# A change to a kernel

A Trainium2 kernel in raw Bass. Each change is traced through the code before it is run; then its result is given, and at the end why.

## The inputs

The reference program's inputs, by name, type and shape:

~~~text
x: float32 [4, 512, 512]
ctx_512: float32 [4, 512, 128]
mask_SxS2_bk1: bool [512, 512]
mask_BxS2_bf0: bool [4, 512]
L0_xattn_Wq: float32 [128, 128]
L0_xattn_bq: float32 [128]
L0_xattn_Wk: float32 [128, 128]
L0_xattn_bk: float32 [128]
L0_ffn_router_w: float32 [512, 8]
L0_ffn_gate_up_w: float32 [8, 512, 512]
L0_ffn_down_w: float32 [8, 256, 512]
L0_ffn_shared_gate_w: float32 [512, 256]
L0_ffn_shared_up_w: float32 [512, 256]
L0_ffn_shared_down_w: float32 [256, 512]
~~~

## The kernel

This version passes the check below. Parts that the changes do not touch are left out, as marked.

~~~python
import numpy as np
import concourse.bass as bass
from concourse import mybir
from contextlib import ExitStack
P = 128
B, S, D, H = 4, 512, 512, 128
T = B * S
TILES = T // P
RT = S // P
KC = D // P
E, K, I = 8, 2, 256
IC = I // P
SHARED = 0
CH = 2
ROUTED = (K * T + E * (P - 1)) // P
JOBS = TILES + ROUTED
EPS = 1e-5
SCALING = float(H) ** -0.5
BIG = 3e38
MASKED = -1e30
SCRATCH = 2048
XS = 4
X2S = 6
TS = 3
LAG = 2
AHEAD = 2
ROW = D + E
CHUNKS = 3 * (E + 1)
EARLY = 3 * (E - 1)
NC = K * TILES
BOUNDS = (0, 2, 3, 5, 7, 9, 11, 13, 14, 15, 16, 17, 18, 19, 20, 21, 21)
BIAS = 8
CAREFUL = 8
READY = EARLY + 1
LAST = CHUNKS - 3
PARTS = ((0, 8), (8, 16), (16, 24), (24, 28), (28, NC))
FIRST = TILES - LAG
def build(nc, x, ctx, mask, kpad, wq, bq, wk, bk, router_w, gate_up_w, down_w, sg_w, su_w, sd_w, out):
    f32r = mybir.dt.float32r
    f32, bf16, f16, i32, u8 = mybir.dt.float32, mybir.dt.bfloat16, mybir.dt.float16, mybir.dt.int32, mybir.dt.uint8
    ALU, ACT, X = mybir.AluOpType, mybir.ActivationFunctionType, mybir.AxisListType.X
    x_t = x.rearrange("b (r p) d -> (b r) p d", p=P)
    out_t = out.rearrange("(t p) d -> t p d", p=P)
    xn_dram = nc.dram_tensor("xn_rows", (T, ROW), f32, kind="Internal").ap()
    xn_t = xn_dram.rearrange("(t p) d -> t p d", p=P)
    stack = ExitStack()
    with stack:
        def sem(name):
            return stack.enter_context(nc.semaphore(name))
        def sems(name, n=XS):
            return [sem(f"{name}{i}") for i in range(n)]
        top_of = [(nc.sbuf_base + 31) // 32 * 32]
        size = {f32: 4, f32r: 4, bf16: 2, f16: 2, i32: 4, u8: 1}
        def at(offset, name, shape, dt=f32):
            return nc.alloc_sbuf_tensor_at(name, shape, dt, offset=offset, align_bytes=32)
        def new(name, shape, dt=f32):
            offset = top_of[0]
            top_of[0] = (offset + int(np.prod(shape[1:])) * size[dt] + 31) // 32 * 32
            assert top_of[0] <= nc.sbuf_usable_end
            return at(offset, name, shape, dt)
        def here():
            return top_of[0]
        gu_hi_at = here()
        gu_hi = new("gu_hi", [P, E + 1, KC, 2 * I], f32r)
        dn_hi_at = here()
        dn_hi = new("dn_hi", [P, E + 1, IC, D], f32r)
        gu_lo_at = here()
        gu_lo = new("gu_lo", [P, E + 1, KC, 2 * I], bf16)
        dn_lo_at = here()
        dn_lo = new("dn_lo", [P, E + 1, IC, D], bf16)
        ctx_in = at(gu_hi_at + 6 * 8192, "ctx_in", [P, TILES, H])
        qkT = at(gu_hi_at + 7 * 8192, "qkT", [P, 2 * T])
        ctxT = at(dn_hi_at + 6 * 4096, "ctxT", [P, 2, S])
        mask_pen = at(dn_hi_at + 7 * 4096, "mask_pen", [P, RT, S], bf16)
        kpad_pen = at(dn_hi_at + 8 * 4096, "kpad_pen", [P, B, S], bf16)
        mask_in = at(gu_lo_at + 6 * 4096, "mask_in", [P, RT, S], u8)
        kpad_in = at(gu_lo_at + 6 * 4096 + 2048, "kpad_in", [P, B, S], u8)
        xn = at(gu_lo_at + 7 * 4096, "xn", [P, XS, D])
        wqk = at(dn_lo_at + 6 * 2048, "wqk", [P, 2, H])
        wqkT = at(dn_lo_at + 6 * 2048 + 1024, "wqkT", [P, 2, H])
        pen = at(dn_lo_at + 7 * 2048, "pen", [P, XS, S], bf16)
        pen1 = at(gu_lo_at + 6 * 4096, "pen1", [P, RT, S], bf16)
        x_hi_at = here()
        x_hi = new("x_hi", [P, TS, KC, P], f32r)
        x_lo_at = here()
        x_lo = new("x_lo", [P, TS, KC, P], f32r)
        x_bf_at = here()
        x_bf = new("x_bf", [P, TS, KC, P], bf16)
        h = new("h", [P, 2, I])
        h_hi = new("h_hi", [P, 2, IC, P], f32r)
        h_lo = new("h_lo", [P, 2, IC, P], f32r)
        h_bf = new("h_bf", [P, 2, IC, P], bf16)
        stage = new("stage", [P, 3, CH, D])
        x2_at = here()
        x2 = new("x2", [P, X2S, D])
        xin_at = here()
        xin = new("xin", [P, XS, D])
        new("xg_end", [P, XS * E])
        y = at(x2_at, "y", [P, XS, D])
        xg = at(xin_at, "xg", [P, XS, ROW])
        arena = [x2_at + XS * D * 4]
        def old(name, shape, dt=f32):
            offset = arena[0]
            arena[0] = (offset + int(np.prod(shape[1:])) * size[dt] + 31) // 32 * 32
            assert arena[0] <= xin_at + XS * D * 4
            return at(offset, name, shape, dt)
        oh = old("oh", [P, K, TILES * E])
        eq_at = arena[0]
        eq = old("eq", [P, TILES, E])
        lgs = old("lgs", [P, TILES, E])
        both = at(eq_at, "both", [P, K, TILES * E])
        both2_at = arena[0]
        both2 = old("both2", [P, K, TILES * E])
        hole = at(both2_at, "hole", [P, ROUTED])
        as_large = at(both2_at, "as_large", [P, 2, E, E])
        place = old("place", [P, TILES, E])
        other = at(arena[0], "other", [P, XS - 1, ROUTED])
        larger = at(arena[0], "larger", [P, 2, E, E])
        cmp = old("cmp", [P, E, TILES])
        ecmp = at(x2_at + XS * D * 4, "ecmp", [P, ROUTED, E], bf16)
        G = old("G", [P, ROUTED, NC], f16)
        R = old("R", [P, ROUTED, NC], f16)
        OB = [at(gu_hi_at + 8 * 8192 + 2 * P * first, f"OB{first}", [P, P, end - first], f16) for first, end in PARTS]
        rows_wide = at(x_hi_at + 2048, "rows_wide", [P, P, NC // 4], f16)
        jobs_wide = at(dn_hi_at + 8 * 4096, "jobs_wide", [P, ROUTED, NC], f16)
        ident = new("ident", [P, P])
        ones = new("ones", [P, P], bf16)
# ... lines 128 to 139 left out
        efl = new("efl", [P, ROUTED])
        ohs = at(x_bf_at + 1024, "ohs", [P, (TILES + 2) * E], bf16)
        p8 = at(x_bf_at + 1024 + 288, "p8", [P, TILES, E])
        top = new("top", [P, K, TILES])
        best = new("best", [P, TILES])
# ... lines 145 to 171 left out
        spent = new("spent", [P, 1])
        zeros = at(x2_at + (X2S - 1) * D * 4, "zeros", [P, D])
        qT = qkT[:, 0:T]
        kT = qkT[:, T:2 * T]
        bank = [stack.enter_context(nc.psum_tensor(f"bank{i}", [P, 512], f32)) for i in range(8)]
# ... lines 177 to 184 left out
        def ps_g(n):
            return bank[0] if n >= TILES - 1 and n % 2 else bank[4]
        def ps_y(n):
            return bank[1] if n >= FIRST - 1 and n % 2 else bank[6]
        def pen_of(t):
            return pen1[:, t % RT, :] if t // RT == 1 else pen[:, t % XS, :]
        def ps_hT(n):
            return bank[7] if n == TILES - 1 else bank[5]
        def rows_T(n):
            src = ps_xT[n % 2 if n >= TILES else 0]
            return src[:].rearrange("p (k t) -> p k t", k=KC)
        ld_w, ld_b, ld_ctx0, ld_ctx1, ld_ctx, ld_mask, ld_rw = (
            sem("ld_w"), sem("ld_b"), sem("ld_ctx0"), sem("ld_ctx1"), sem("ld_ctx"), sem("ld_mask"), sem("ld_rw"))
        ld_x, ld_st, st_xn, st_y = sems("ld_x"), sems("ld_st", 3), sems("st_xn"), sems("st_y", X2S)
        gt_xg, add_y = sems("gt_xg"), sems("add_y")
        st_trash, st_p8 = sem("st_trash"), sem("st_p8")
        c_ident, c_half, c_table, zero_s = sem("c_ident"), sem("c_half"), sem("c_table"), sem("zero_s")
        hi_s, lo_s, lolast_s, rwhi_s, rwlo_s = sem("hi_s"), sem("lo_s"), sem("lolast_s"), sem("rwhi_s"), sem("rwlo_s")
        bq_ready, wT_ps, wT_ready, ctxT_ps, ctxT_ready, proj_ps, proj_ready = (
            sem("bq_ready"), sem("wT_ps"), sem("wT_ready"), sem("ctxT_ps"), sem("ctxT_ready"), sem("proj_ps"),
            sem("proj_ready"))
        pen_ready, pens_s, pen_s = sem("pen_ready"), sem("pens_s"), sem("pen_s")
        score_ps, raw_s, max_s, nbias_s, exp_s, rinv_s, x2_s = (
            sem("score_ps"), sem("raw_s"), sem("max_s"), sem("nbias_s"), sem("exp_s"), sem("rinv_s"), sem("x2_s"))
        bn1_s, bn2_s, mv1_s, mv2_s, ve_s, rstd_s, nrstd_s, nmr_s, xn_s = (
            sem("bn1_s"), sem("bn2_s"), sem("mv1_s"), sem("mv2_s"), sem("ve_s"), sem("rstd_s"), sem("nrstd_s"), sem("nmr_s"), sem("xn_s"))
        xT_ps, xhi_s, xbf_s, xlo_s, logit_ps = (
            sem("xT_ps"), sem("xhi_s"), sem("xbf_s"), sem("xlo_s"), sem("logit_ps"))
        g_ps, act_s, sm_s, h_s, hT_ps, hhi_s, hbf_s, hlo_s, y_ps, y_s = (
            sem("g_ps"), sem("act_s"), sem("sm_s"), sem("h_s"), sem("hT_ps"), sem("hhi_s"), sem("hbf_s"), sem("hlo_s"),
            sem("y_ps"), sem("y_s"))
        lgs_s, pexp_s, p8_s, oh_s, ohs_s, rank_ps, G_s, R_s, OB_s, map_ps, wide_s, expert_s, row_s, table_s, scatter_s, need_s = (
            sem("lgs_s"), sem("pexp_s"), sem("p8_s"), sem("oh_s"), sem("ohs_s"), sem("rank_ps"), sem("G_s"), sem("R_s"),
            sem("OB_s"), sem("map_ps"), sem("wide_s"), sem("expert_s"), sem("row_s"), sem("table_s"), sem("scatter_s"), sem("need_s"))
        pool_step, dve_step, ylast_s = sem("pool_step"), sem("dve_step"), sem("ylast_s")
        block = stack.enter_context(nc.Block())
        gu_src = gate_up_w.rearrange("e (k p) f -> e p k f", p=P)
        dn_src = down_w.rearrange("e (k p) d -> e p k d", p=P)
        def third(pair, c):
            place, i = c // 3, c % 3
            return pair[0][:, place, CH * i:CH * (i + 1), :] if i < 2 else pair[1][:, place]
        def chunks(s):
            return range(BOUNDS[s], BOUNDS[s + 1])
        def stored_xn(t):
            return 16 * (t // XS + 1)
        def stored_y(t):
            return 16 * (t // X2S + 1)
        @block.sync
        def _(sp):
            ctx_rows = ctx.rearrange("b (r p) h -> p (b r) h", p=P)
            sp.dma_start(wqk[:, 0, :], wq).then_inc(ld_w, 16)
            sp.dma_start(wqk[:, 1, :], wk).then_inc(ld_w, 16)
            sp.dma_start(ctx_in[:, 0:RT], ctx_rows[:, 0:RT]).then_inc(ld_ctx0, 16)
            for t in range(AHEAD):
                sp.dma_start(xin[:, t, :], x_t[t]).then_inc(ld_x[t], 16)
            for i in range(2):
                for half, w in enumerate((sg_w, su_w)):
                    sp.dma_start(stage[:, i, :, half * I:(half + 1) * I],
                                 w.rearrange("(k p) f -> p k f", p=P)[:, CH * i:CH * (i + 1), :]).then_inc(ld_st[i], 16)
            sp.dma_start(ctx_in[:, RT:2 * RT], ctx_rows[:, RT:2 * RT]).then_inc(ld_ctx1, 16)
            for t in range(AHEAD, XS):
                sp.dma_start(xin[:, t, :], x_t[t]).then_inc(ld_x[t], 16)
            sp.dma_start(rw[:], router_w.rearrange("(k p) e -> p k e", p=P)).then_inc(ld_rw, 16)
            sp.dma_start(stage[:, 2], sd_w.rearrange("(k p) d -> p k d", p=P)).then_inc(ld_st[2], 16)
            sp.dma_start(ctx_in[:, 2 * RT:], ctx_rows[:, 2 * RT:]).then_inc(ld_ctx, 16)
            def weights(c):
                expert, i = c // 3 - 1, c % 3
                sp.wait_ge(lo_s, c - 2)
                src = gu_src[expert, :, CH * i:CH * (i + 1), :] if i < 2 else dn_src[expert]
                sp.dma_start(stage[:, i], src).then_inc(ld_st[i], 16)
            def x_load(t):
                sp.wait_ge(x2_s, t - XS + 1)
                sp.dma_start(xin[:, t % XS, :], x_t[t]).then_inc(ld_x[t % XS], 16)
            def xn_store(t):
                sp.wait_ge(xn_s, t + 1)
                sp.dma_start(xn_t[t][:, 0:D], xn[:, t % XS, :]).then_inc(st_xn[t % XS], 16)
            def y_store(t):
                sp.wait_ge(y_s, t + 1)
                sp.dma_start(out_t[t], x2[:, t % X2S, :]).then_inc(st_y[t % X2S], 16)
            for s in range(TILES):
                if s + XS < TILES:
                    x_load(s + XS)
                for c in chunks(s)[0:1]:
                    weights(c + 3)
                if 0 <= s - LAG - 1 < TILES - LAG - 2:
                    y_store(s - LAG - 1)
                for c in chunks(s)[1:]:
                    weights(c + 3)
                xn_store(s)
# ... lines 274 to 281 left out
        def _(pool):
            steps = [0]
            def then(ins):
                steps[0] += 1
                ins.then_inc(pool_step, 1)
                pool.wait_ge(pool_step, steps[0])
            g = nc.gpsimd
            def iota(dst, pattern, base_, mult):
                return g.iota(dst, pattern=pattern, base=base_, channel_multiplier=mult,
                              allow_small_or_imprecise_dtypes=True)
            then(g.memset(ident[:], 0.0))
# ... lines 293 to 310 left out
            g.affine_select(out=triangle[:], in_=triangle[:], compare_op=ALU.is_gt, fill=0.0, base=0,
                            pattern=[[1, P]], channel_multiplier=-1).then_inc(c_table, 1)
            def inv_std(r, first, end, number):
                g.tensor_scalar(ve[:, r, first:end], mv[:, r, first:end, 1], EPS, None, ALU.add).then_inc(ve_s, 1)
                pool.wait_ge(ve_s, number)
                g.tensor_tensor(rstd[:, r, first:end], ve[:, r, first:end], mhalf[:, first:end], ALU.pow).then_inc(rstd_s, 1)
            def negated_std(t):
                r = (t - AHEAD) % XS
                g.tensor_scalar(nrstd[:, r:r + 1], rstd[:, r, 1:2], -1.0, None, ALU.mult).then_inc(nrstd_s, 1)
            def first_inv_std(t):
                pool.wait_ge(mv1_s, t + 1)
                inv_std((t - AHEAD) % XS, 1, 2, t + 1)
            def pair_inv_std(s):
                if s + AHEAD < TILES:
                    pool.wait_ge(mv1_s, s + AHEAD + 1)
                pool.wait_ge(mv2_s, s + 1)
                inv_std(s % XS, 0, 2 if s + AHEAD < TILES else 1, s + AHEAD + 1)
                pool.wait_ge(rstd_s, s + AHEAD + 1)
                if s < TILES - 1:
                    g.tensor_scalar(nmr[:, s % XS:s % XS + 1], mv[:, s % XS, 0, 0:1], rstd[:, s % XS, 0:1], -1.0,
                                    ALU.mult, ALU.mult).then_inc(nmr_s, 1)
                if BIAS <= s + AHEAD < TILES:
                    negated_std(s + AHEAD)
            def penalty(t):
                pool.wait_ge(max_s, t - XS + 1)
                g.tensor_tensor(pen[:, t % XS, :], mask_pen[:, t % RT, :], kpad_pen[:, t // RT, :],
                                ALU.add).then_inc(pen_s, 1)
            def low_part(c):
                pool.wait_ge(hi_s, c + 1)
                g.tensor_tensor(third((gu_lo, dn_lo), c), stage[:, c % 3], third((gu_hi, dn_hi), c).bitcast(f32),
                                ALU.subtract).then_inc(lo_s, 1)
            first_inv_std(0)
            low_part(0)
            first_inv_std(1)
            def clear_spare_rows():
                g.memset(zeros[:], 0.0).then_inc(zero_s, 1)
                pool.wait_ge(zero_s, 1)
                g.dma_start(out_t[TILES:TILES + XS].rearrange("r p d -> p r d"),
                            zeros[:].unsqueeze(1).to_broadcast([P, XS, D])).then_inc(st_trash, 16)
            def late_low(c):
                if c % 3 < 2:
                    t = TILES - XS + c % 3
                    pool.wait_ge(st_xn[t % XS], stored_xn(t))
                    pool.wait_ge(xT_ps, t + 1)
                else:
                    pool.wait_ge(max_s, TILES)
                low_part(c)
            for s in range(TILES):
                if s == TILES - 1:
                    late_low(EARLY)
                if s == 0:
                    pair_inv_std(s)
                    pool.wait_ge(pens_s, 2)
                    low_part(1)
                    clear_spare_rows()
                elif s == 1:
                    pair_inv_std(s)
                    pool.wait_ge(rwhi_s, 1)
                    g.tensor_tensor(rw_lo[:], rw[:], rw_hi[:].bitcast(f32), ALU.subtract).then_inc(rwlo_s, 1)
                    low_part(2)
                else:
                    if s + 2 in range(2 * RT, TILES):
                        penalty(s + 2)
                    for c in chunks(s)[0:1]:
                        low_part(c)
                    pair_inv_std(s)
                    for c in chunks(s)[1:]:
                        low_part(c)
            pool.wait_ge(pexp_s, TILES)
            g.tensor_scalar(p8[:], pexp[:], BIG, 1.0, ALU.min, ALU.add).then_inc(p8_s, 1)
            def gather(n):
                r = n % XS
                if n < TILES + XS:
                    pool.wait_ge(table_s, 1)
                else:
                    pool.wait_ge(h_s, n - XS + 1)
                g.indirect_dma_start(
                    out=xg[:, r, :], out_offset=None, in_=xn_dram,
                    in_offset=bass.IndirectOffsetOnAxis(ap=jgather[:, n - TILES:n - TILES + 1], axis=0),
                    bounds_check=T - 1).then_inc(gt_xg[r], 16)
            def needed(n, d):
                return pool.value_load(jneed[0:1, d - 1, n - TILES:n - TILES + 1], min_val=16,
                                       max_val=16 * (ROUTED // XS + 1))
            def scatter(n):
                r, turn = n % XS, (n - TILES) // XS
                first = n < TILES + 2 * XS - 1
                if n == TILES + 2 * XS - 1:
                    pool.wait_ge(need_s, XS - 1)
                need = [] if first else [needed(n, d) for d in range(1, XS)]
                pool.wait_ge(y_s, n + 1)
                if n == JOBS - 1:
                    pool.wait_ge(ylast_s, 1)
                for d in range(1, XS):
                    if not first:
                        pool.wait_ge(add_y[(n - d) % XS], need[d - 1])
                    elif n - d >= TILES:
                        pool.wait_ge(add_y[(n - d) % XS], 16 * ((n - d - TILES) // XS + 1))
                g.indirect_dma_start(
                    out=out, out_offset=bass.IndirectOffsetOnAxis(ap=jscatter[:, n - TILES:n - TILES + 1], axis=0),
                    in_=y[:, r, :], in_offset=None, bounds_check=T + XS * P - 1, compute_op=ALU.add).then_inc(add_y[r], 16)
            for t in range(TILES - XS, TILES):
                pool.wait_ge(st_xn[t % XS], stored_xn(t))
# ... lines 413 to 429 left out
        def _(act):
            a = nc.scalar
            act.dma_start(bqk[:, 0:1], bq.rearrange("(p o) -> p o", o=1)).then_inc(ld_b, 16)
            act.dma_start(bqk[:, 1:2], bk.rearrange("(p o) -> p o", o=1)).then_inc(ld_b, 16)
            act.dma_start(mask_in[:], mask.rearrange("(r p) s -> p r s", p=P)).then_inc(ld_mask, 16)
            act.dma_start(kpad_in[:].rearrange("p b s -> p (b s)"),
                          kpad.rearrange("b s -> (b s)").partition_broadcast(P)).then_inc(ld_mask, 16)
            def ctx_copy(b):
                act.wait_ge(ctxT_ps, b + 1)
                if b >= 2:
                    act.wait_ge(proj_ps, 2 * (b - 1))
                a.copy(ctxT[:, b % 2, :], ps_ctxT[b][:]).then_inc(ctxT_ready, 1)
            def projection(b, w):
                act.wait_ge(proj_ps, 2 * b + w + 1)
                a.activation((qT, kT)[w][:, b * S:(b + 1) * S], ps_proj[b][w][:], ACT.Identity, bias=bqk[:, w:w + 1],
                             scale=SCALING if w == 0 else 1.0).then_inc(proj_ready, 1)
            def expo(s):
                if s >= BIAS:
                    act.wait_ge(nrstd_s, s + 1 - BIAS)
                    act.wait_ge(max_s, s + 1)
                    a.mul(nbias[:, s % XS:s % XS + 1], rowmax[:, s % XS:s % XS + 1],
                          nrstd[:, (s - AHEAD) % XS:(s - AHEAD) % XS + 1]).then_inc(nbias_s, 1)
                act.wait_ge(nbias_s, s + 1)
                a.activation(ps_score[s % 2][:], ps_score[s % 2][:], ACT.Exp, bias=nbias[:, s % XS:s % XS + 1],
                             scale=rstd[:, (s - AHEAD) % XS, 1:2], accum_out=rowsum[:, s % XS:s % XS + 1]).then_inc(exp_s, 1)
            def high_part(c):
                act.wait_ge(ld_st[c % 3], 16 * (c // 3 + (2 if c % 3 < 2 else 1)))
                a.copy(third((gu_hi, dn_hi), c), stage[:, c % 3]).then_inc(hi_s, 1)
            def half_tanh(n):
                act.wait_ge(g_ps, n + 1)
                if n >= 2:
                    act.wait_ge(hT_ps, n - 1)
                a.activation(h[:, n % 2, :], ps_g(n)[:, 0:I], ACT.Tanh, scale=0.5).then_inc(act_s, 1)
            def x_high(n):
                act.wait_ge(xT_ps, n + 1)
                if n >= TS:
                    act.wait_ge(g_ps, n - TS + 1)
                    act.wait_ge(logit_ps, min(n - TS + 1, TILES))
                a.copy(x_hi[:, n % TS], rows_T(n)).then_inc(xhi_s, 1)
                a.copy(x_bf[:, n % TS], rows_T(n)).then_inc(xbf_s, 1)
            def h_high(n):
                act.wait_ge(hT_ps, n + 1)
                if n >= 2:
                    act.wait_ge(y_ps, n - 1)
                bank_ = ps_hT(n)[:, 0:I].rearrange("p (c t) -> p c t", c=IC)
                a.copy(h_hi[:, n % 2], bank_).then_inc(hhi_s, 1)
                a.copy(h_bf[:, n % 2], bank_).then_inc(hbf_s, 1)
            def chosen_exp(t):
                act.wait_ge(logit_ps, t + 1)
                a.activation(pexp[:, t, :], ps_logit[:, E * t:E * (t + 1)], ACT.Exp, scale=-1.0).then_inc(pexp_s, 1)
            def normal(s):
                act.wait_ge(nmr_s, s + 1)
                if s >= XS:
                    act.wait_ge(st_xn[s % XS], stored_xn(s - XS))
                    act.wait_ge(xT_ps, s - XS + 1)
                a.activation(xn[:, s % XS, :], x2[:, s % X2S, :], ACT.Identity, bias=nmr[:, s % XS:s % XS + 1],
                             scale=rstd[:, s % XS, 0:1]).then_inc(xn_s, 1)
            act.wait_ge(wT_ps, 1)
            a.copy(wqkT[:].rearrange("p w o -> p (w o)"), ps_wT[:, 0:2 * H]).then_inc(wT_ready, 1)
            ctx_copy(0)
            act.wait_ge(ld_b, 32)
            a.mul(bqk[:, 0:1], bqk[:, 0:1], SCALING).then_inc(bq_ready, 1)
            act.wait_ge(bq_ready, 1)
            projection(0, 0)
            projection(0, 1)
            high_part(0)
            def late_high(c):
                if c % 3 < 2:
                    act.wait_ge(score_ps, TILES)
                else:
                    act.wait_ge(pen_s, TILES - 2 * RT)
                high_part(c)
            for s in range(TILES):
                j = s - LAG
                expo(s)
                if s == 0:
                    high_part(1)
                    ctx_copy(1)
                    projection(1, 0)
                else:
                    normal(s - 1)
                if s in (5, 6):
                    projection(2, s - 5)
                if s in (9, 10):
                    projection(3, s - 9)
                if s == 1:
                    projection(1, 1)
                    act.wait_ge(ld_rw, 16)
                    a.copy(rw_hi[:], rw[:]).then_inc(rwhi_s, 1)
                    x_high(0)
                    high_part(2)
                if j >= 0:
                    if s == 2:
                        high_part(3)
                    half_tanh(j)
                    if s != 2:
                        for c in chunks(s)[0:1]:
                            high_part(c)
                    x_high(s - 1)
                    if s < TILES - 1:
                        h_high(j)
                        chosen_exp(j)
                    for c in chunks(s)[1:]:
                        high_part(c)
                    if s in (3, 7):
                        ctx_copy(2 if s == 3 else 3)
                if s == TILES - 2:
                    late_high(EARLY)
            chosen_exp(FIRST - 1)
            h_high(FIRST - 1)
            x_high(TILES - 1)
            chosen_exp(TILES - 2)
            late_high(EARLY + 1)
            late_high(EARLY + 2)
            act.wait_ge(lgs_s, 2)
            chosen_exp(TILES - 1)
            half_tanh(TILES - 2)
            a.copy(jobs_wide[:], jcolb[:].unsqueeze(2).to_broadcast([P, ROUTED, NC])).then_inc(wide_s, 1)
            a.copy(rows_wide[:], iotap[:].unsqueeze(2).to_broadcast([P, P, NC // 4])).then_inc(wide_s, 1)
            half_tanh(TILES - 1)
            act.wait_ge(c_half, 1)
            a.activation(spent[:], mhalf[:, 0:1], ACT.Silu)
            act.wait_ge(map_ps, len(PARTS))
            late_high(EARLY + 3)
            def silu(n):
                e = act.value_load(jexpert[0:1, n - TILES:n - TILES + 1], min_val=1, max_val=E)
                act.wait_ge(g_ps, n + 1)
                act.wait_ge(hT_ps, n - 1)
                a.activation(h[:, n % 2, :], ps_g(n)[:, 0:I], ACT.Silu,
                             scale=xg[:, n % XS, bass.ds(e + (D - 1), 1)]).then_inc(act_s, 1)
# ... lines 560 to 577 left out
        def _(dve):
            v = nc.vector
            def x_stats(t):
                r = (t - AHEAD) % XS
                dve.wait_ge(ld_x[t % XS], 16 * (t // XS + 1))
                v.bn_stats(bn[:, r, 1, :], xin[:, t % XS, :]).then_inc(bn1_s, 1)
            def x_mean(t):
                r = (t - AHEAD) % XS
                dve.wait_ge(bn1_s, t + 1)
                v.bn_aggr(mv[:, r, 1, :], bn[:, r, 1, :]).then_inc(mv1_s, 1)
            def x2_stats(t):
                dve.wait_ge(x2_s, t + 1)
                v.bn_stats(bn[:, t % XS, 0, :], x2[:, t % X2S, :]).then_inc(bn2_s, 1)
            def x2_mean(t):
                dve.wait_ge(bn2_s, t + 1)
                v.bn_aggr(mv[:, t % XS, 0, :], bn[:, t % XS, 0, :]).then_inc(mv2_s, 1)
            def raw_scores(t):
                dve.wait_ge(score_ps, t + 1)
                dve.wait_ge(mv1_s, t + 1)
                v.scalar_tensor_tensor(ps_score[t % 2][:], xin[:, t % XS, :], mv[:, (t - AHEAD) % XS, 1, 0:1],
                                       ps_score[t % 2][:], ALU.subtract, ALU.mult).then_inc(raw_s, 1)
            def mask_and_max(t):
                dve.wait_ge(raw_s, t + 1)
                if t < 2 * RT:
                    dve.wait_ge(pens_s, t // RT + 1)
                else:
                    dve.wait_ge(pen_s, t - 2 * RT + 1)
                v.tensor_tensor_reduce(out=ps_score[t % 2][:], in0=ps_score[t % 2][:], in1=pen_of(t), scale=1.0,
                                       scalar=MASKED / 2, op0=ALU.add, op1=ALU.max,
                                       accum_out=rowmax[:, t % XS:t % XS + 1]).then_inc(max_s, 1)
            def neg_max(t):
                dve.wait_ge(max_s, t + 1)
                dve.wait_ge(rstd_s, t + 1)
                v.tensor_scalar(nbias[:, t % XS:t % XS + 1], rowmax[:, t % XS:t % XS + 1],
                                rstd[:, (t - AHEAD) % XS, 1:2], -1.0, ALU.mult, ALU.mult).then_inc(nbias_s, 1)
            def inv_sum(t):
                dve.wait_ge(exp_s, t + 1)
                v.reciprocal(rinv[:, t % XS:t % XS + 1], rowsum[:, t % XS:t % XS + 1]).then_inc(rinv_s, 1)
            def residual(t):
                dve.wait_ge(rinv_s, t + 1)
                if t >= X2S:
                    dve.wait_ge(st_y[t % X2S], stored_y(t - X2S))
                elif t == X2S - 1:
                    dve.wait_ge(st_trash, 16)
                v.scalar_tensor_tensor(x2[:, t % X2S, :], ps_score[t % 2][:], rinv[:, t % XS:t % XS + 1],
                                       xin[:, t % XS, :], ALU.mult, ALU.add).then_inc(x2_s, 1)
            def x_low(n):
                dve.wait_ge(xbf_s, n + 1)
                if n >= TS:
                    dve.wait_ge(g_ps, n - TS + 1)
                    dve.wait_ge(logit_ps, min(n - TS + 1, TILES))
                v.tensor_tensor(x_lo[:, n % TS], rows_T(n), x_hi[:, n % TS].bitcast(f32), ALU.subtract).then_inc(xlo_s, 1)
            def h_low(n):
                dve.wait_ge(hbf_s, n + 1)
                if n >= 2:
                    dve.wait_ge(y_ps, n - 1)
                v.tensor_tensor(h_lo[:, n % 2], ps_hT(n)[:, 0:I].rearrange("p (c t) -> p c t", c=IC),
                                h_hi[:, n % 2].bitcast(f32), ALU.subtract).then_inc(hlo_s, 1)
            def gated_shared(n):
                dve.wait_ge(act_s, n + 1)
                v.scalar_tensor_tensor(h[:, n % 2, :], h[:, n % 2, :], 1.0, ps_g(n)[:, 0:I], ALU.add,
                                       ALU.mult).then_inc(sm_s, 1)
                dve.wait_ge(sm_s, n + 1)
                v.scalar_tensor_tensor(h[:, n % 2, :], ps_g(n)[:, I:2 * I], 0.5, h[:, n % 2, :], ALU.mult,
                                       ALU.mult).then_inc(h_s, 1)
            def y_shared(n):
                dve.wait_ge(y_ps, n + 1)
                dve.wait_ge(xn_s, n + 1)
                v.tensor_tensor(x2[:, n % X2S, :], ps_y(n)[:], x2[:, n % X2S, :], ALU.add).then_inc(y_s, 1)
            def penalties(b):
                dve.wait_ge(pen_ready, 2)
                v.tensor_tensor((pen, pen1)[b][:], mask_pen[:], kpad_pen[:, b, :].unsqueeze(1).to_broadcast([P, RT, S]),
                                ALU.add).then_inc(pens_s, 1)
            x_stats(0)
            x_mean(0)
            dve.wait_ge(ld_mask, 32)
            v.tensor_scalar(mask_pen[:], mask_in[:], MASKED, None, ALU.mult).then_inc(pen_ready, 1)
            v.tensor_scalar(kpad_pen[:], kpad_in[:], MASKED, None, ALU.mult).then_inc(pen_ready, 1)
            penalties(0)
            for s in range(TILES):
                j = s - LAG
                raw_scores(s)
                mask_and_max(s)
                if s < BIAS:
                    neg_max(s)
                if s == 0:
                    x_stats(1)
                    x_mean(1)
                elif s == 1:
                    penalties(1)
                else:
                    x_low(j)
                if LAG <= s < TILES - AHEAD:
                    x_stats(s + AHEAD)
                if j >= 1:
                    h_low(j - 1)
                if LAG <= s < TILES - AHEAD:
                    x_mean(s + AHEAD)
                inv_sum(s)
                residual(s)
                if s == TILES - 1:
                    x2_stats(s)
                    x2_mean(s)
                if j >= 0:
                    gated_shared(j)
                if s < TILES - 1:
                    x2_stats(s)
                    if j >= 1:
                        y_shared(j - 1)
                    x2_mean(s)
                    if s < LAG:
                        x_stats(s + AHEAD)
                        x_mean(s + AHEAD)
            steps = [0]
            def then(ins):
                steps[0] += 1
                ins.then_inc(dve_step, 1)
                dve.wait_ge(dve_step, steps[0])
            def wide(column, shape):
                return column.unsqueeze(2).to_broadcast(shape)
            def fetch(part, first, end):
                dve.wait_ge(logit_ps, end)
                if part == 0:
                    dve.wait_ge(pexp_s, end)
                    dve.wait_ge(st_y[(TILES - X2S) % X2S], stored_y(TILES - X2S))
                else:
                    dve.wait_ge(pexp_s, end - 1)
                    dve.wait_ge(st_y[(TILES - X2S + 1) % X2S], stored_y(TILES - X2S + 1))
                v.tensor_copy(lgs[:, first:end, :].rearrange("p t e -> p (t e)"), ps_logit[:, E * first:E * end]).then_inc(lgs_s, 1)
                dve.wait_ge(lgs_s, part + 1)
            def choose(k, first, end):
                n = end - first
                src = lgs[:, first:end, :]
                ids = idx8[:].unsqueeze(1).to_broadcast([P, n, E])
                chosen = oh[:, k].rearrange("p (t e) -> p t e", e=E)[:, first:end, :]
                then(v.tensor_reduce(top[:, k, first:end], src, X, ALU.max))
                then(v.tensor_tensor(eq[:, first:end, :], src, wide(top[:, k, first:end], [P, n, E]), ALU.is_equal))
                then(v.tensor_tensor(eq[:, first:end, :], eq[:, first:end, :], ids, ALU.mult))
                then(v.tensor_reduce(best[:, first:end], eq[:, first:end, :], X, ALU.max))
                then(v.tensor_tensor(chosen, ids, wide(best[:, first:end], [P, n, E]), ALU.is_equal))
                if k == 0:
                    then(v.scalar_tensor_tensor(src, chosen, -BIG, src, ALU.mult, ALU.add))
            def sum_of_choices(first, end):
                v.tensor_tensor(ohs[:, (first + 1) * E:(end + 1) * E], oh[:, 0, first * E:end * E], oh[:, 1, first * E:end * E],
                                ALU.add).then_inc(ohs_s, 1)
            def clear_ends():
                dve.wait_ge(g_ps, FIRST)
                dve.wait_ge(logit_ps, FIRST)
                v.memset(ohs[:, 0:E], 0.0)
                v.memset(ohs[:, (TILES + 1) * E:], 0.0)
            def choose_both(first, end):
# ... lines 729 to 733 left out
                then(v.tensor_tensor(as_large[:], seen, own, ALU.is_ge))
                then(v.tensor_tensor(as_large[:], as_large[:], below[:].unsqueeze(1).to_broadcast([P, n, E, E]), ALU.mult))
                then(v.tensor_tensor(larger[:], larger[:], as_large[:], ALU.max))
                then(v.tensor_reduce(eq[:, first:end, :], larger[:], X, ALU.add))
                v.tensor_scalar(ohs[:, (first + 1) * E:(end + 1) * E].rearrange("p (t e) -> p t e", e=E),
                                eq[:, first:end, :], float(K), None, ALU.is_lt).then_inc(ohs_s, 1)
                for k in range(K):
                    v.tensor_scalar(oh[:, k].rearrange("p (t e) -> p t e", e=E)[:, first:end, :], eq[:, first:end, :],
                                    float(k), None, ALU.is_equal).then_inc(oh_s, 1)
            def last_normal():
                t = TILES - 1
                dve.wait_ge(rstd_s, t + AHEAD + 1)
                dve.wait_ge(st_xn[t % XS], stored_xn(t - XS))
                dve.wait_ge(xT_ps, t - XS + 1)
                v.tensor_scalar(xn[:, t % XS, :], x2[:, t % X2S, :], mv[:, t % XS, 0, 0:1], rstd[:, t % XS, 0:1],
                                ALU.subtract, ALU.mult).then_inc(xn_s, 1)
            def weights_of_choices():
                dve.wait_ge(p8_s, 1)
                v.reciprocal(p8[:], p8[:]).then_inc(p8_s, 1)
            def count():
                dve.wait_ge(rank_ps, 1)
                then(v.tensor_tensor(cmp[:], wide(ps_rank[:, TILES * E:], [P, E, TILES]), k128[:].unsqueeze(1).to_broadcast([P, E, TILES]), ALU.is_gt))
                then(v.tensor_reduce(ntile[:, 4:], cmp[:], X, ALU.add))
                then(v.tensor_tensor_scan(base[:], ones[:, 0:E], ntile[:, 3:3 + E], 0.0, ALU.mult, ALU.add))
                then(v.scalar_tensor_tensor(place[:], base[:].unsqueeze(1).to_broadcast([P, TILES, E]), float(P),
                                            ps_rank[:, 0:TILES * E].rearrange("p (t e) -> p t e", e=E), ALU.mult, ALU.add))
            def place_of_choice():
                dve.wait_ge(oh_s, K)
                then(v.tensor_tensor(both2[:], oh[:], place[:].rearrange("p t e -> p (t e)").unsqueeze(1).to_broadcast(
                    [P, K, TILES * E]), ALU.mult))
                with nc.allow_low_precision("whole numbers"):
                    then(v.tensor_reduce(slot[:], both2[:].rearrange("p k (t e) -> p (k t) e", e=E), X, ALU.add))
                v.tensor_scalar(job[:], slot[:], 7, None, ALU.logical_shift_right)
                then(v.tensor_scalar(row[:], slot[:], P - 1, None, ALU.bitwise_and))
                then(v.tensor_copy(jobf[:], job[:]))
                v.tensor_copy(rowf[:], row[:]).then_inc(row_s, 1)
            def job_of_choice():
                dve.wait_ge(wide_s, 2)
                v.tensor_tensor(G[:], jobs_wide[:], jobf[:].unsqueeze(1).to_broadcast([P, ROUTED, NC]),
                                ALU.is_equal).then_inc(G_s, 1)
                dve.wait_ge(G_s, 1)
                v.tensor_tensor(R[:], G[:], tokens[:].unsqueeze(1).to_broadcast([P, ROUTED, NC]), ALU.mult).then_inc(R_s, 1)
            def row_of_choice(part):
                first, end = PARTS[part]
                n = end - first
                dve.wait_ge(row_s, 1)
                v.tensor_tensor(OB[part][:], rows_wide[:, :, 0:n], rowf[:, first:end].unsqueeze(1).to_broadcast([P, P, n]),
                                ALU.is_equal).then_inc(OB_s, 1)
            def job_experts():
                then(v.tensor_tensor(ends[:], base[:], ntile[:, 4:], ALU.add))
                then(v.tensor_tensor(ecmp[:], wide(jcol[:], [P, ROUTED, E]),
                                     ends[:].unsqueeze(1).to_broadcast([P, ROUTED, E]), ALU.is_ge))
                then(v.tensor_reduce(efl[:], ecmp[:], X, ALU.add))
                then(v.tensor_scalar(jexpert[:], efl[:], float(E - 1), 1.0, ALU.min, ALU.add))
                v.tensor_scalar(jlow[:], jexpert[:, 0:CAREFUL], 3.0, 3.0, ALU.mult, ALU.add).then_inc(expert_s, 1)
            def scatter_waits():
                for d in range(1, XS):
                    then(v.tensor_tensor(other[:, d - 1, d:], efl[:, d:], efl[:, 0:ROUTED - d], ALU.not_equal))
                    v.scalar_tensor_tensor(jneed[:, d - 1, d:], other[:, d - 1, d:], 16.0, turns16[:, 0:ROUTED - d],
                                           ALU.mult, ALU.add).then_inc(need_s, 1)
            def rows_to_gather():
                dve.wait_ge(map_ps, len(PARTS))
                v.tensor_scalar(jgather[:], ps_map, -1.0, 0.0, ALU.add, ALU.max).then_inc(table_s, 1)
            def rows_to_scatter():
                then(v.tensor_scalar(hole[:], ps_map, 0.0, None, ALU.is_equal))
                then(v.tensor_tensor(hole[:], hole[:], pidx[:, 0:ROUTED], ALU.mult))
                v.scalar_tensor_tensor(jscatter[:], ps_map, -1.0, hole[:], ALU.add, ALU.add).then_inc(scatter_s, 1)
            def last_low(c):
                if c % 3 < 2:
                    t = TILES - 2 + c % 3
                    dve.wait_ge(st_xn[t % XS], stored_xn(t))
                    dve.wait_ge(xT_ps, t + 1)
                else:
                    dve.wait_ge(max_s, TILES)
                dve.wait_ge(hi_s, c + 1)
                v.tensor_tensor(third((gu_lo, dn_lo), c), stage[:, c % 3], third((gu_hi, dn_hi), c).bitcast(f32),
                                ALU.subtract).then_inc(lolast_s, 1)
            last_normal()
            x_low(TILES - 2)
            fetch(0, 0, FIRST)
            choose(0, 0, FIRST)
            x_low(TILES - 1)
            choose(1, 0, FIRST)
            clear_ends()
# ... lines 818 to 838 left out
            def gated(n):
                e = dve.value_load(jexpert[0:1, n - TILES:n - TILES + 1], min_val=1, max_val=E)
                dve.wait_ge(act_s, n + 1)
                v.scalar_tensor_tensor(h[:, n % 2, :], ps_g(n)[:, I:2 * I], xg[:, n % XS, bass.ds(e + (D - 1), 1)],
                                       h[:, n % 2, :], ALU.mult, ALU.mult).then_inc(h_s, 1)
            def y_routed(n):
                dve.wait_ge(y_ps, n + 1)
                if n < TILES + XS:
                    dve.wait_ge(st_y[n % XS], 16 * ((TILES - 1 - n % XS) // X2S + 1))
                else:
                    dve.wait_ge(add_y[n % XS], 16 * ((n - TILES) // XS))
                v.tensor_copy(y[:, n % XS, :], ps_y(n)[:]).then_inc(y_s, 1)
            x_low(TILES)
            for n in range(TILES, JOBS):
                if n > TILES:
# ... lines 854 to 869 left out
        def _(pe):
            tn = nc.tensor
            def ctx_transpose(b):
                pe.wait_ge((ld_ctx0, ld_ctx1, ld_ctx, ld_ctx)[b], 16)
                if b == 1:
                    pe.wait_ge(wT_ready, 1)
                elif b:
                    pe.wait_ge(proj_ready, 3 * (b - 1))
                for r in range(RT):
                    last = tn.transpose(ps_ctxT[b][:, r * P:(r + 1) * P], ctx_in[:, b * RT + r, :], ident[:])
                last.then_inc(ctxT_ps, 1)
            def projection(b, w):
                pe.wait_ge(ctxT_ready, b + 1)
                if b == 0:
                    pe.wait_ge(wT_ready, 1)
                elif w:
                    pe.wait_ge(proj_ready, 2 if b == 1 else 2 * b + 1)
                tn.matmul(ps_proj[b][w][:], wqkT[:, w, :], ctxT[:, b % 2, :], start=True, stop=True).then_inc(proj_ps, 1)
            def scores(t):
                pe.wait_ge(proj_ready, 2 * (t // RT + 1))
                if t >= 2:
                    pe.wait_ge(x2_s, t - 1)
                tn.matmul(ps_score[t % 2][:], qT[:, t * P:(t + 1) * P], kT[:, (t // RT) * S:(t // RT + 1) * S], start=True,
                          stop=True).then_inc(score_ps, 1)
            def xn_transpose(t):
                pe.wait_ge(xn_s, t + 1)
                if t:
                    pe.wait_ge(xbf_s, t)
                    pe.wait_ge(xlo_s, t)
                for k in range(KC):
                    last = tn.transpose(ps_xT[0][:, k * P:(k + 1) * P], xn[:, t % XS, k * P:(k + 1) * P], ident[:])
                last.then_inc(xT_ps, 1)
# ... lines 902 to 916 left out
            def gate_up_high(n, e):
                pe.wait_ge(xhi_s, n + 1)
                if n == TILES - 1:
                    pe.wait_ge(x2_s, n)
                elif n > TILES + 1:
                    pe.wait_ge(h_s, n - 1)
                elif n:
                    pe.wait_ge(h_s, min(n, TILES))
                for k in range(KC):
                    tn.matmul(ps_g(n)[:], x_hi[:, n % TS, k, :], gu_hi[:, e, k, :], start=(k == 0), stop=False)
            def gate_up_low(n, e):
                pe.wait_ge(xbf_s, n + 1)
                for k in range(KC):
                    tn.matmul(ps_g(n)[:], x_bf[:, n % TS, k, :], gu_lo[:, e, k, :], start=False, stop=False)
            def logit_product(t, i):
                dst = ps_logit[:, E * t:E * (t + 1)]
                x_part = x_hi if i < KC else x_lo
                last = tn.matmul(dst, x_part[:, t % TS, i % KC, :], rw_hi[:, i % KC, :], start=(i == 0),
                                 stop=(i == 2 * KC - 1))
                if i < KC:
                    tn.matmul(dst, x_bf[:, t % TS, i, :], rw_lo[:, i, :], start=False, stop=False)
                if i == 2 * KC - 1:
                    last.then_inc(logit_ps, 1)
            def gate_up_low_and_logits(n, e):
                pe.wait_ge(pexp_s, n)
                pe.wait_ge(xbf_s, n + 1)
                for k in range(KC):
                    logit_product(n, k)
                    tn.matmul(ps_g(n)[:], x_bf[:, n % TS, k, :], gu_lo[:, e, k, :], start=False, stop=False)
# ... lines 946 to 961 left out
            def gate_up_rest(n, e):
                pe.wait_ge(xlo_s, n + 1)
                for k in range(KC):
                    last = tn.matmul(ps_g(n)[:], x_lo[:, n % TS, k, :], gu_hi[:, e, k, :], start=False, stop=(k == KC - 1))
                last.then_inc(g_ps, 1)
            def h_transpose(n):
                pe.wait_ge(h_s, n + 1)
                if n == TILES:
                    pe.wait_ge(hlo_s, n - 1)
                    pe.wait_ge(hbf_s, n - 1)
                elif n and n != TILES - 1:
                    pe.wait_ge(hlo_s, n)
                    pe.wait_ge(hbf_s, n)
                for c in range(IC):
                    last = tn.transpose(ps_hT(n)[:, c * P:(c + 1) * P], h[:, n % 2, c * P:(c + 1) * P], ident[:])
                last.then_inc(hT_ps, 1)
# ... lines 978 to 994 left out
            def ranks():
                pe.wait_ge(ohs_s, 2)
                pe.wait_ge(c_table, 1)
                tn.matmul(ps_rank, ones[:], ohs[:, 0:(TILES + 1) * E], start=True, stop=False)
                for d in range(2, TILES + 1):
                    tn.matmul(ps_rank[:, d * E:], ones[:], ohs[:, E:(TILES + 2 - d) * E], start=False, stop=False)
                last = tn.matmul(ps_rank, triangle[:], ohs[:, E:], start=False, stop=True)
                last.then_inc(rank_ps, 1)
            def job_rows(part):
                first, end = PARTS[part]
                pe.wait_ge(OB_s, part + 1)
                for i in range(first, end):
                    last = tn.matmul(ps_map, OB[part][:, :, i - first], R[:, :, i], start=(i == 0), stop=(i == NC - 1))
                last.then_inc(map_ps, 1)
            def keep_busy(count, spare=bank[2]):
                for _ in range(count):
                    tn.transpose(spare[:, 0:P], ident[:], ident[:])
# ... lines 1012 to 1095 left out
            def x_transpose(n):
                pe.wait_ge(gt_xg[n % XS], 16 * ((n - TILES) // XS + 1))
                if n > TILES + 1:
                    pe.wait_ge(xbf_s, n - 1)
                    pe.wait_ge(xlo_s, n - 1)
                elif n == TILES:
                    pe.wait_ge(xbf_s, TILES)
                    pe.wait_ge(xlo_s, TILES)
                for k in range(KC):
                    last = tn.transpose(ps_xT[n % 2][:, k * P:(k + 1) * P], xg[:, n % XS, k * P:(k + 1) * P], ident[:])
                last.then_inc(xT_ps, 1)
# ... lines 1107 to 1129 left out
_INS = ['x', 'ctx_512', 'mask_SxS2_bk1', 'mask_BxS2_bf0', 'L0_xattn_Wq', 'L0_xattn_bq', 'L0_xattn_Wk',
        'L0_xattn_bk', 'L0_ffn_router_w', 'L0_ffn_gate_up_w', 'L0_ffn_down_w', 'L0_ffn_shared_gate_w',
        'L0_ffn_shared_up_w', 'L0_ffn_shared_down_w']
def kernel(**inputs):
# ... lines 1134 to 1137 left out
    for name in _INS:
        a = np.ascontiguousarray(inputs[name])
        arrays[f"in_{name}"] = a
        args.append(nc.dram_tensor(f"in_{name}", a.shape, mybir.dt.from_np(a.dtype), kind="ExternalInput").ap())
    args.append(nc.dram_tensor("out_rows", (T + XS * P, D), mybir.dt.float32, kind="ExternalOutput").ap())
# ... lines 1143 to 1146 left out
~~~

## The check

Each version is built for the chip and then run in the instruction-level simulator with its race detector on. The run must end, and the outputs must be finite and agree with the reference within bounds. A version can fail by a data race, a semaphore race, a deadlock, NaN or inf, wrong values, a read of memory that it has not written, or a refusal by the build. The simulator fills memory that was never written with NaN and refuses most reads of bytes that still belong to an earlier tile.

## Change 1, to the kernel above

~~~diff
--- before.py
+++ after.py
@@ -217,6 +217,7 @@
             sem("lgs_s"), sem("pexp_s"), sem("p8_s"), sem("oh_s"), sem("ohs_s"), sem("rank_ps"), sem("G_s"), sem("R_s"),
             sem("OB_s"), sem("map_ps"), sem("wide_s"), sem("expert_s"), sem("row_s"), sem("table_s"), sem("scatter_s"), sem("need_s"))
         pool_step, dve_step, ylast_s = sem("pool_step"), sem("dve_step"), sem("ylast_s")
+        kpad_s = sem("kpad_s")
         block = stack.enter_context(nc.Block())
         gu_src = gate_up_w.rearrange("e (k p) f -> e p k f", p=P)
         dn_src = down_w.rearrange("e (k p) d -> e p k d", p=P)
@@ -332,6 +333,7 @@
                 if BIAS <= s + AHEAD < TILES:
                     negated_std(s + AHEAD)
             def penalty(t):
+                pool.wait_ge(kpad_s, 1)
                 pool.wait_ge(max_s, t - XS + 1)
                 g.tensor_tensor(pen[:, t % XS, :], mask_pen[:, t % RT, :], kpad_pen[:, t // RT, :],
                                 ALU.add).then_inc(pen_s, 1)
@@ -340,6 +342,7 @@
                 g.tensor_tensor(third((gu_lo, dn_lo), c), stage[:, c % 3], third((gu_hi, dn_hi), c).bitcast(f32),
                                 ALU.subtract).then_inc(lo_s, 1)
             first_inv_std(0)
+            pool.wait_ge(pens_s, 2)
             low_part(0)
             first_inv_std(1)
             def clear_spare_rows():
@@ -359,15 +362,18 @@
                 if s == TILES - 1:
                     late_low(EARLY)
                 if s == 0:
+                    low_part(1)
                     pair_inv_std(s)
-                    pool.wait_ge(pens_s, 2)
-                    low_part(1)
-                    clear_spare_rows()
                 elif s == 1:
-                    pair_inv_std(s)
                     pool.wait_ge(rwhi_s, 1)
                     g.tensor_tensor(rw_lo[:], rw[:], rw_hi[:].bitcast(f32), ALU.subtract).then_inc(rwlo_s, 1)
+                    pair_inv_std(s)
                     low_part(2)
+                    clear_spare_rows()
+                elif s == 2:
+                    pair_inv_std(s)
+                    for c in chunks(s):
+                        low_part(c)
                 else:
                     if s + 2 in range(2 * RT, TILES):
                         penalty(s + 2)
@@ -501,10 +507,14 @@
                 high_part(c)
             for s in range(TILES):
                 j = s - LAG
-                expo(s)
+                if s != 1:
+                    expo(s)
                 if s == 0:
                     high_part(1)
                     ctx_copy(1)
+                    expo(1)
+                    act.wait_ge(ld_mask, 32)
+                    a.mul(kpad_pen[:, 2:, :], kpad_in[:, 2:, :], MASKED).then_inc(kpad_s, 1)
                     projection(1, 0)
                 else:
                     normal(s - 1)
@@ -519,12 +529,9 @@
                     x_high(0)
                     high_part(2)
                 if j >= 0:
-                    if s == 2:
-                        high_part(3)
                     half_tanh(j)
-                    if s != 2:
-                        for c in chunks(s)[0:1]:
-                            high_part(c)
+                    for c in chunks(s)[0:1]:
+                        high_part(c)
                     x_high(s - 1)
                     if s < TILES - 1:
                         h_high(j)
@@ -652,21 +659,37 @@
             x_mean(0)
             dve.wait_ge(ld_mask, 32)
             v.tensor_scalar(mask_pen[:], mask_in[:], MASKED, None, ALU.mult).then_inc(pen_ready, 1)
-            v.tensor_scalar(kpad_pen[:], kpad_in[:], MASKED, None, ALU.mult).then_inc(pen_ready, 1)
+            v.tensor_scalar(kpad_pen[:, 0:2, :], kpad_in[:, 0:2, :], MASKED, None, ALU.mult).then_inc(pen_ready, 1)
             penalties(0)
-            for s in range(TILES):
+            penalties(1)
+            raw_scores(0)
+            mask_and_max(0)
+            neg_max(0)
+            x_stats(1)
+            x_mean(1)
+            raw_scores(1)
+            mask_and_max(1)
+            neg_max(1)
+            inv_sum(0)
+            residual(0)
+            x_stats(2)
+            x_mean(2)
+            x2_stats(0)
+            x2_mean(0)
+            inv_sum(1)
+            residual(1)
+            x_stats(3)
+            x_mean(3)
+            for s in range(2, TILES):
                 j = s - LAG
                 raw_scores(s)
                 mask_and_max(s)
                 if s < BIAS:
                     neg_max(s)
-                if s == 0:
-                    x_stats(1)
-                    x_mean(1)
-                elif s == 1:
-                    penalties(1)
-                else:
-                    x_low(j)
+                if s == 2:
+                    x2_stats(1)
+                    x2_mean(1)
+                x_low(j)
                 if LAG <= s < TILES - AHEAD:
                     x_stats(s + AHEAD)
                 if j >= 1:
@@ -685,9 +708,6 @@
                     if j >= 1:
                         y_shared(j - 1)
                     x2_mean(s)
-                    if s < LAG:
-                        x_stats(s + AHEAD)
-                        x_mean(s + AHEAD)
             steps = [0]
             def then(ins):
                 steps[0] += 1
~~~

### Trace

1. Hunks in order.
- New semaphore `kpad_s`.
- `penalty(t)` on Pool gains `pool.wait_ge(kpad_s, 1)`.
- Pool waits for `pens_s` 2 before `low_part(0)`.
- Pool trips 0, 1 and 2 are reordered: `low_part(1)` precedes `pair_inv_std(0)`, `rw_lo` precedes `pair_inv_std(1)`, and `clear_spare_rows()` moves to trip 1. Trip 2 computes its pair before chunks 3 and 4.
- ACT runs `expo(1)` inside trip 0, then waits for `ld_mask` 32 and does `a.mul(kpad_pen[:, 2:, :], kpad_in[:, 2:, :], MASKED)`, which increments `kpad_s`.
- ACT `high_part(3)` moves after `half_tanh(0)`.
- DVE writes only `kpad_pen[:, 0:2, :]` and issues `penalties(1)` right after `penalties(0)`. Trips 0 and 1 are unrolled, and `x2_stats(1)`/`x2_mean(1)` go into trip 2.

2. Start of Pool. Can the early `pens_s` wait block it? DVE reaches both `penalties` calls after `x_mean(0)`, `ld_mask` 32 and `pen_ready` 2. `pen_ready` gets its two increments from the two tensor_scalars in front. Nothing there needs Pool, so the wait closes. `low_part(0)` needs `hi_s` 1, from ACT's `high_part(0)` before its loop.

3. DVE trips 0 and 1.
- `neg_max(0)` needs `rstd_s` 1, from Pool's `first_inv_std(0)`, which precedes the new wait.
- `x_mean(1)` gives `mv1_s` 2, and Pool answers with `rstd_s` 2, which `neg_max(1)` needs.
- `inv_sum(0)` needs `exp_s` 1. `inv_sum(1)` needs `exp_s` 2, from ACT's `expo(1)`, which waits for `nbias_s` 2, already produced.
- `ctx_copy(1)` stands before `expo(1)` as in the old order. `projection(1, 0)` is now behind `expo(1)`. Could PE require `proj_ready` 3 before `scores(1)`? `scores(1)` asks for only 2, and `projection(1,1)` on PE also asks for only 2. The PE main loop is left out, so the printed helpers show no cycle.

4. Pool pair counts.
- `pair_inv_std(0)` needs `mv1_s` 3 and `mv2_s` 1. `x_mean(2)` and `x2_mean(0)` both precede `inv_sum(1)`. It raises `rstd_s` to 3.
- `pair_inv_std(1)` needs `mv1_s` 4, from `x_mean(3)`, and `mv2_s` 2, from `x2_mean(1)` in DVE trip 2. That one follows `neg_max(2)`, which needs `rstd_s` 3, already there.
- `pair_inv_std(2)` needs `mv1_s` 5 and `mv2_s` 3. `x2_mean(2)` follows `gated_shared(0)`, which needs `act_s` 1. Chunks 3 and 4 are not on that path, while chunks 0 and 1 are done. The order closes.

5. Chunks. `chunks(2)` is `range(3, 5)`. ACT does 3 after `half_tanh(0)` and 4 later, each once. `high_part(3)` reads stage slot 0, which `weights(3)` fills after `lo_s` 1. Pool does low parts 0, 1, 2, 3, 4 in order, so `lo_s` keeps its meaning for `weights`.

6. `clear_spare_rows` writes `zeros`, x2 slot 5. The first other writer is `residual(5)`, which waits for `st_trash` 16. The move to trip 1 is covered.

7. `kpad_pen[:, 2:]`. The first reader is `penalty(8)` in Pool trip 6, behind `kpad_s` 1. `penalties(0)` and `penalties(1)` read rows 0 and 1, which DVE writes before `pen_ready` 2. The destination is therefore ordered. The multiply by MASKED on ACT, u8 to bf16 in SBUF, is an affine operation that this engine offers.

8. Does the source of that multiply still hold the padding mask? `mask_in` lies at `gu_lo_at + 6 * 4096`, 2048 bytes. `kpad_in` lies 2048 bytes further, 4 rows of 512 bytes. `pen1` lies at `gu_lo_at + 6 * 4096` with 4 x 512 bf16, 4096 bytes, so it covers both inputs. `kpad_in[:, 2:, :]` is bytes 3072 to 4095, exactly `pen1[:, 3, :]`. `penalties(1)` writes all of `pen1`, after a wait on `pen_ready` 2 only; nothing there waits for `kpad_s`. Before the change, `pen_ready` 2 meant that all of `kpad_in` had been consumed. Now it means rows 0 and 1 only.

9. Is this a race or a fixed order? ACT's multiply follows `expo(1)`, whose `nbias_s` 2 comes from DVE's `neg_max(1)`. DVE issued that after `penalties(1)`. The Trainium skill's VectorE page says that a next op does not start until the pipe empties, but warns that this is not a visibility fence. In between stand the semaphore-gated `raw_scores`, `mask_and_max` and `neg_max` for two tiles. The kernel also relies on a later increment covering an earlier DVE instruction: `job` is written without an increment before `then(... row ...)`, then read. So the overwrite comes before the read on every schedule. It is an ordered overwrite, and a race report is only a lesser possibility.

10. What values result? The ACT input is the bytes of bf16 penalties. A bf16 near -1e30 has nonzero bytes, which times MASKED give values near -1e32, finite in bf16. Byte s of row 2 comes from column s//2 of `pen1[:, 3]`, and byte s of row 3 from column 256 + s//2. The mask contents are not printed. Taking a causal mask and an empty padding mask, partition p of `pen1[:, 3]` is masked above column 384 + p. Row 3 is then masked at least from s = 258 + 2p. For tile 15 at p = 0 this wrongly removes keys 258 to 384, and similarly for nearly every other partition. Any real padding bits for batches 2 and 3 are lost as well.

11. How does that spread? `penalty(t)` adds `kpad_pen[:, t // RT, :]` for tiles 8 to 15. Wrongly masked keys get probability 0, rowsum and possibly rowmax change, and `x2`, the normalised rows and the router choices follow. Every number stays finite: -2.5e32 is inside fp32, and exp of a huge negative is 0. All bytes were written, so there is no unwritten read.

12. Weighing. The semaphore chains and chunk order close on the printed lines, and the added memory is nothing but a semaphore. The certain fault is `penalties(1)` destroying `kpad_in[:, 2:]` before ACT converts it. The forecast is a run that ends with finite but wrong rows in the later batches. The remaining doubt is whether the test masks make the damage small, or whether the detector does not accept the in-order DVE completion.

Verdict before the run: it gives wrong values (chance of passing: 6 in 100).

### Result

The version read memory that it had not written, or went out of bounds.

~~~text
RuntimeError: Attempt to read data for sbuf tensor kpad_in_59 (id: 16) accessed memory that's potentially conflicting with
  - pen1_64 (line 55, 
~~~

## Trying a fix

Step 8 found it: the cut message's `kpad_in_59` (id 16) is `kpad_in`, read by ACT, and its `pen1_64` is the overwriter. Here `penalties(1)` is made to wait for `kpad_s`; since `expo(0)` and step 9's `expo(1)` both depend on it, the multiply also moves before ACT's loop.

~~~diff
--- before.py
+++ after.py
@@ -499,4 +499,6 @@
             projection(0, 0)
             projection(0, 1)
+            act.wait_ge(ld_mask, 32)
+            a.mul(kpad_pen[:, 2:, :], kpad_in[:, 2:, :], MASKED).then_inc(kpad_s, 1)
             high_part(0)
             def late_high(c):
@@ -514,6 +516,4 @@
                     ctx_copy(1)
                     expo(1)
-                    act.wait_ge(ld_mask, 32)
-                    a.mul(kpad_pen[:, 2:, :], kpad_in[:, 2:, :], MASKED).then_inc(kpad_s, 1)
                     projection(1, 0)
                 else:
@@ -662,4 +662,5 @@
             v.tensor_scalar(kpad_pen[:, 0:2, :], kpad_in[:, 0:2, :], MASKED, None, ALU.mult).then_inc(pen_ready, 1)
             penalties(0)
+            dve.wait_ge(kpad_s, 1)
             penalties(1)
             raw_scores(0)
~~~

The single `kpad_s` increment now follows the last read of `kpad_in[:, 2:, :]`, and `pen1` is written after it. ACT reaches the multiply through loads, transposes and batch 0's projections, none of which asks for DVE work on the printed lines, so the new wait should close. Pool's `penalty` wait keeps its meaning. The remaining risk is a second fault in the reordered start, where part of the PE code is left out. Chance of passing: 86 in 100.

The patched version passed the check.

The run confirms that the moved multiply and the wait for `kpad_s` close the fault without a deadlock; it was not run on a chip. The patch cures the fault but gives up the multiply's place after `expo(1)` and holds `penalties(1)` behind ACT's batch 0 projections and the multiply. `raw_scores(0)` needed those projections already, since `scores(0)` waits for `proj_ready` 2; for it, only the wait for the multiply is new. Placed before `act.wait_ge(wT_ps, 1)`, the multiply would wait only for the mask loads; that placement was not run.

## Why change 1 failed

The check refuses most reads of bytes that hold another tile's data. Before the change, DVE converted the whole padding mask, so `pen_ready` 2 told `penalties(1)` that every source byte had been read. Part of that read then moved to ACT, which the count does not cover.

A chip would be harmed too: by the code's own order the multiply would take penalty bytes for padding flags. Not run.

The trace in hindsight. Steps 8 and 9 reach the cause, and the byte sums recount correctly. The false turn is step 11, which takes "All bytes were written, so there is no unwritten read" to mean that the run goes on. It assumed that written bytes may be read under any name. The check's own text says that the simulator "refuses most reads of bytes that still belong to an earlier tile", and the result's class, memory not written or out of bounds, takes in such a read. The read is refused at the `a.mul`, before any output can be compared. Step 12's forecast of a run that ends with finite but wrong rows, and the verdict of wrong values, are therefore false.

Its doubt about in-order DVE completion was needless: `neg_max(1)` waits for `rstd_s` 2, which Pool's `first_inv_std(1)` raises only after its wait for `pens_s` 2, so semaphores order the write of `pen1` before the multiply. The patched version turns that order round, with the read first.

Step 10 worked out values from an assumed causal mask and an empty padding mask. No printed line gives the mask contents, so its key ranges are unsupported, and the refusal does not depend on them.

To carry over. When part of a conversion moves to another engine, check that the wait guarding reuse of its source bytes still covers that part. If an overlapping tensor is certain to be written first, this simulator refuses most reads under the old name before any value is compared.
